# A change to a kernel

A Trainium2 kernel in raw Bass. Each change is traced through the code before it is run; then its result is given, and at the end why.

## The inputs

From the reference program:

~~~python
kernel_name = 'mk_adj_preln_d1_adj_r2_5e1ae0'
~~~

The reference program's inputs, by name, type and shape:

~~~text
x: float32 [32, 256, 512]
adj: float32 [32, 256, 256]
L0_gnn_n2e_q_w: float32 [512, 512]
L0_gnn_n2e_q_b: float32 [512]
L0_gnn_n2e_k_w: float32 [512, 512]
L0_gnn_n2e_k_b: float32 [512]
L0_gnn_n2e_v_w: float32 [512, 512]
L0_gnn_n2e_v_b: float32 [512]
L0_gnn_e2n_q_w: float32 [512, 512]
L0_gnn_e2n_q_b: float32 [512]
L0_gnn_e2n_k_w: float32 [512, 512]
L0_gnn_e2n_k_b: float32 [512]
L0_gnn_e2n_v_w: float32 [512, 512]
L0_gnn_e2n_v_b: float32 [512]
L0_gnn_norm1_g: float32 [512]
L0_gnn_norm1_b: float32 [512]
L0_gnn_norm2_g: float32 [512]
L0_gnn_norm2_b: float32 [512]
L0_gnn_norm3_g: float32 [512]
L0_gnn_norm3_b: float32 [512]
L0_gnn_ffn_w1: float32 [2048, 512]
L0_gnn_ffn_b1: float32 [2048]
L0_gnn_ffn_w2: float32 [512, 2048]
L0_gnn_ffn_b2: float32 [512]
~~~

## The kernel

This version passes the check below. Parts that the changes do not touch are left out, as marked.

~~~python
from contextlib import ExitStack
import concourse.bass as bass
from concourse import mybir
F32 = mybir.dt.float32
F32R = mybir.dt.float32r
BF16 = mybir.dt.bfloat16
ALU = mybir.AluOpType
ACT = mybir.ActivationFunctionType
AX_X = mybir.AxisListType.X
P = 128
B, N, D, H = 32, 256, 512, 8
HD = D // H
FF = 4 * D
DC = D // P
NT = N // P
PAIRS = H // 2
FT = FF // P
ROWS = 4 * P
RT = ROWS // P
PASSES = B * N // ROWS
SCALE = HD ** -0.5
LN_EPS = 1e-5
MASKED = -1e30
GROUPS = 8
BN_S, BN_A = 6, 2
BLOCK = 32
ROW_STEP = 4 * D
QUAD = 4
QUADS = H // QUAD
SIDE_PIECES = [
# ... lines 31 to 45 stand in the diff
               ("g", 4), ("g", 5), ("g", 6), ("g", 7)]
SETUP_WEIGHTS = 6
WEIGHTS_AT_QUADS = {0: 6, 1: 7}
WEIGHTS_MID, WEIGHTS_END = (8, 9), (10, 11)
WEIGHTS_IN_QUADS = {0: 8, 1: 9}
W_PLACES = 6
COLUMN_VECTORS = ["n2e_q_b", "n2e_k_b", "e2n_q_b", "e2n_k_b", "norm1_g", "norm1_b"]
WEIGHTS = ["n2e_q_w", "n2e_k_w", "n2e_v_w", "e2n_q_w", "e2n_k_w", "e2n_v_w"]
def hold(engine, passed):
    engine.sem_inc(passed, 1)
class FeedWeights:
    PARTS = 8
    HALVES = 2 * PARTS
    SIZE = FF
    ORDER = [0, 2, 4, 6, 8, 9, 10, 1, 3, 11, 5, 7, 12, 13, 14, 15]
    FIRST = 4
    AT_QUADS_EDGES = {0: (0,), 1: (1, 2)}
    AT_QUADS_END = {1: (3,)}
    def __init__(self, nc, ctx, w1, w2):
        self.base = (nc.sbuf_base + 31) // 32 * 32
        self.region = ctx.enter_context(nc.sbuf_tensor("matrices", [P, 2 * self.PARTS * self.SIZE], F32R))
        assert nc.sbuf_base == self.base + 8 * self.PARTS * self.SIZE
        self.w1_dram, self.w2_dram = w1, w2
        self.staged = [ctx.enter_context(nc.semaphore(f"feed_staged{i}")) for i in range(4)]
        self.hi_ready = ctx.enter_context(nc.semaphore("feed_hi_ready"))
        self.lo_ready = ctx.enter_context(nc.semaphore("feed_lo_ready"))
    def place(self, i):
        if i < self.FIRST:
            return (1, 1) if i == 1 else (0, max(i, 1))
# ... lines 75 to 98 left out
class Half:
    def __init__(self, att, batch, par, pos, before=None, side=None, ahead=True, turn=None):
        self.att, self.batch, self.par, self.pos = att, batch, par, pos
        self.before, self.side, self.ahead, self.turn = before, side, ahead, turn
        self.head0 = pos * H
        self.slot = slot_of(att, batch)
        self.is_first = att == 1 and isinstance(batch, int) and batch == 0
        self.is_second = att == 1 and isinstance(batch, int) and batch == 1
        self.is_last = att == 2 and self.slot == 1
# ... lines 108 to 112 left out
        self.splits = END_SPLITS if self.is_before_last else LAST_SPLITS if self.is_last else \
            SECOND_SPLITS if self.is_second else SIDE_SPLITS
class Side:
    def __init__(self, att, batch, par):
        self.att, self.batch, self.par = att, batch, par
        self.slot = slot_of(att, batch)
# ... lines 119 to 125 left out
        self.late = self.index in (2, 2 * B - 1)
# ... lines 127 to 130 left out
def first_half(k, par, before=True, side=True, ahead=True):
# ... lines 132 to 141 left out
    return Half(2, B - 1, 1, 2 * B - 1, before=end, ahead=False)
def at_least(engine, semaphore, value):
    if isinstance(value, int) and value <= 0:
        return
    engine.wait_ge(semaphore, value)
class Rows:
    def __init__(self, nc, ctx):
        def sb(name, shape, dt=F32):
            return ctx.enter_context(nc.sbuf_tensor(name, shape, dt))
        def sem(name):
            return ctx.enter_context(nc.semaphore(name))
        start = nc.sbuf_base
        place = (nc.sbuf_base + 31) // 32 * 32
        self.z1 = sb("z1", [P, RT, D])
        assert nc.sbuf_base == place + 4 * RT * D
        self.rows = {1: nc.alloc_sbuf_tensor_at("rows1", [P, PAIRS, NT * P], F32, offset=place)}
        self.pe_again = nc.alloc_sbuf_tensor_at("pe_again", [P, NT, D], F32, offset=place + 4 * NT * D)
        place = (nc.sbuf_base + 31) // 32 * 32
        self.z_blocks = sb("z_blocks", [P, DC, ROWS])
        assert nc.sbuf_base == place + 4 * DC * ROWS
        self.blocks = nc.alloc_sbuf_tensor_at("blocks", [P, DC, N], F32, offset=place)
        self.turned = nc.alloc_sbuf_tensor_at("turned", [P, 2, N], F32, offset=place + 4 * DC * N)
        self.adj_raw = nc.alloc_sbuf_tensor_at("adj_raw", [P, NT, N], F32, offset=place + 4 * (DC + 2) * N)
        place = (nc.sbuf_base + 31) // 32 * 32
        self.z_t = sb("z_t", [P, DC, ROWS])
        assert nc.sbuf_base == place + 4 * DC * ROWS
        self.pe = [nc.alloc_sbuf_tensor_at(f"pe{i}", [P, NT, D], F32, offset=place + i * 4 * NT * D) for i in range(2)]
        place = (nc.sbuf_base + 31) // 32 * 32
        self.z_t_hi, self.z_t_lo = sb("z_t_hi", [P, DC, ROWS], F32R), sb("z_t_lo", [P, DC, ROWS], F32R)
# ... lines 171 to 176 stand in the diff
        self.row_stats, self.row_mv = sb("row_stats", [P, NT, BN_S]), sb("row_mv", [P, NT, BN_A])
        self.row_var, self.row_rstd = sb("row_var", [P, NT]), sb("row_rstd", [P, NT])
        self.gain2_c, self.bias2_c, self.b1_c = sb("gain2_c", [P, DC]), sb("bias2_c", [P, DC]), sb("b1_c", [P, FT])
# ... lines 180 to 185 stand in the diff
        self.s_res = sem("residual_added")
        self.s_row_stats = sem("row_stats_ready")
        self.s_row_var = sem("row_var_ready")
        self.s_row_rstd = sem("row_rstd_ready")
        self.s_ln = sem("rows_normalised")
        self.s_node = sem("node_stored")
        self.s_z_blocks = sem("z_blocks_loaded")
        self.s_z_turned = sem("z_turned")
        self.s_z_raw = sem("z_t_ready")
# ... lines 195 to 207 stand in the diff
            r = self.rows[h.slot][:, :, t * P:(t + 1) * P]
            pool.wait_ge(self.s_biased, NT * h.pos + t + 1)
            add = pool.tensor_tensor(r, r, src[:, t, :].rearrange("p (c n) -> p c n", c=PAIRS), ALU.add)
        add.then_inc(self.s_res, 1)
    def row_moments(self, dve, h):
        dve.wait_ge(self.s_res, h.pos + 1)
        for t in range(NT):
            dve.bn_stats(self.row_stats[:, t, :], self.rows[h.slot][:, :, t * P:(t + 1) * P]).then_inc(self.s_row_stats, 1)
        for t in range(NT):
            dve.wait_ge(self.s_row_stats, h.pos * 2 * NT + t + 1)
            hold(dve, self.s_passed["dve"])
            dve.bn_aggr(self.row_mv[:, t, :], self.row_stats[:, t, :]).then_inc(self.s_row_stats, 1)
        dve.wait_ge(self.s_row_stats, (h.pos + 1) * 2 * NT)
        dve.tensor_scalar(self.row_var[:, :], self.row_mv[:, :, 1], LN_EPS, None, ALU.add).then_inc(self.s_row_var, 1)
    def row_power(self, pool, h):
        pool.wait_ge(self.s_row_var, h.pos + 1)
        pool.tensor_tensor(self.row_rstd[:, :], self.row_var[:, :], self.neg_half[:, :], ALU.pow)\
            .then_inc(self.s_row_rstd, 1)
    def normalise(self, pool, h):
        pool.wait_ge(self.s_row_rstd, h.pos + 1)
        for t in range(NT):
            r = self.rows[h.slot][:, :, t * P:(t + 1) * P]
            last = pool.tensor_scalar(r, r, self.row_mv[:, t, 0:1], self.row_rstd[:, t:t + 1], ALU.subtract, ALU.mult)
        last.then_inc(self.s_ln, 1)
    def z_turn(self, dve, r, c):
        if c == 0:
            dve.wait_ge(self.s_z_blocks, (r + 1) * 16 * (P // BLOCK))
        dve.transpose(self.z_t[:, c, :], self.z_blocks[:, c, :]).then_inc(self.s_z_turned, 1)
    def z_raw(self, act, r, c):
# ... lines 237 to 245 left out
    def store_node(self, sp, half, node_rows):
        sp.wait_ge(self.s_ln, half.pos + 1)
        hold(sp, self.s_passed["sp"])
        for t in range(NT):
            sp.dma_start(node_rows[bass.ds(half.batch * N + t * P, P), :].rearrange("p (c n) -> p c n", c=PAIRS),
                         self.rows[half.slot][:, :, t * P:(t + 1) * P]).then_inc(self.s_node, 16)
        sp.wait_ge(self.s_node, (half.batch + 1) * 16 * NT)
        hold(sp, self.s_passed["sp"])
def attention_part(nc, x, adj, adj_t, w, columns, bv1_row, bv2_row, peeled_rows, node_rows, ff_columns, feed, late):
    with ExitStack() as ctx:
        def sb(name, shape, dt=F32):
            return ctx.enter_context(nc.sbuf_tensor(name, shape, dt))
        def ps(name):
            return ctx.enter_context(nc.psum_tensor(name, [P, 512], F32))
        def sem(name):
            return ctx.enter_context(nc.semaphore(name))
# ... lines 262 to 270 left out
        q_hi = {1: sb("q1_hi", [P, PAIRS, N], F32R), 2: late.qk[0]}
        q_lo = {1: sb("q1_lo", [P, PAIRS, N], F32R), 2: late.qk[1]}
        k_hi = {1: sb("k1_hi", [P, PAIRS, N], F32R), 2: late.qk[2]}
        k_lo = {1: sb("k1_lo", [P, PAIRS, N], F32R), 2: late.qk[3]}
        pe_t_hi, pe_t_lo = [], []
        for i in range(2):
            pe_t_hi.append(place(DC, N))
            pe_t_lo.append(place(DC, N))
        w_extra = [nc.alloc_sbuf_tensor_at(f"w_extra{i}", [P, CH, D], F32, offset=feed.base + 4 * (taken[0] + i * CH * D))
                   for i in range(2)]
        edge_t_hi, edge_t_lo = place(DC, N), place(DC, N)
        v_rows = {1: sb("v1", [P, NT, D]),
# ... lines 283 to 285 left out
        mask = {a: sb(f"mask{a}", [P, NT, N], BF16) for a in (1, 2)}
        probs, probs_t = sb("probs", [P, QUAD, NT, N]), sb("probs_t", [P, QUAD, NT, N])
        late.rows[2] = sb("rows2", [P, PAIRS, NT * P])
        rows, heads_ps, inv_sums, ident, neg_half = late.rows, late.heads_ps, late.inv_sums, late.ident, late.neg_half
        bv_row = {a: sb(f"bv{a}_row", [P, D]) for a in (1, 2)}
        col = {n: sb(f"{n}_col", [P, DC]) for n in COLUMN_VECTORS}
        neg_max = sb("neg_max", [P, QUAD, NT])
        sums = {a: sb(f"sums{a}", [P, NT, H]) for a in (1, 2)}
        x_stats, x_mv = sb("x_stats", [P, NT, BN_S]), sb("x_mv", [P, NT, BN_A])
        x_var, x_rstd, x_shift = (sb(n, [P, NT]) for n in ("x_var", "x_rstd", "x_shift"))
        bias_parts = sb("bias_parts", [P, 2 * DC])
        quad_ps = [ps(f"quad_ps{i}") for i in range(QUAD)]
# ... lines 298 to 331 left out
        s_probs_out = sem("probs_t_ready")
        s_pv, s_rows, s_inv, s_biased = late.s_pv, late.s_rows, late.s_inv, late.s_biased
# ... lines 334 to 336 left out
        edge_rows = nc.dram_tensor("edge_rows", [N, D], F32).ap()
        HALVES = 2 * len(WEIGHTS)
        stage = [rows[a][:, :, :].rearrange("p (c a) n -> p c (a n)", c=CH) for a in (1, 2)]
# ... lines 340 to 372 left out
        def _(sp):
            def load_x(batch, par):
                hold(sp, s_passed["sp"])
                sp.dma_start(pe[par][:, :, :], x[bass.ds(batch * N, N), :].rearrange(
                    "(t p) d -> p t d", p=P)).then_inc(s_x, 16)
            def load_adj(att, batch):
                src = adj_t if att == 1 else adj
                hold(sp, s_passed["sp"])
                sp.dma_start(adj_raw[:, :, :], src[bass.ds(batch * N, N), :].rearrange(
                    "(t p) n -> p t n", p=P)).then_inc(s_adj, 16)
            def store_pe(batch, par):
                sp.wait_ge(s_pe, batch + 1)
                hold(sp, s_passed["sp"])
                sp.dma_start(peeled_rows[bass.ds(batch * N, N), :].rearrange(
                    "(t p) d -> p t d", p=P), pe[par][:, :, :]).then_inc(s_pe_stored, 16)
            def load_blocks(side):
                if side.att == 1:
                    sp.wait_ge(s_pe_stored, (side.batch + 1) * 16)
                    src = peeled_rows[side.batch * N:(side.batch + 1) * N, :]
# ... lines 392 to 395 left out
                at_least(sp, s_b_lo, side.turned)
                hold(sp, s_passed["sp"])
                for b in range(P // BLOCK):
                    sp.dma_start(blocks[b * BLOCK:(b + 1) * BLOCK, :, :].rearrange("j c (a i) -> j c a i", i=BLOCK),
                                 src.rearrange("(a j) (c n) -> j c a n", j=BLOCK, c=DC)
                                 [:, :, :, b * BLOCK:(b + 1) * BLOCK]).then_inc(s_blocks, 16)
            def store_edge(half):
                sp.wait_ge(s_ln, half.pos + 1)
                hold(sp, s_passed["sp"])
                for t in range(NT):
                    sp.dma_start(edge_rows[t * P:(t + 1) * P, :].rearrange("p (c n) -> p c n", c=PAIRS),
                                 rows[half.slot][:, :, t * P:(t + 1) * P]).then_inc(s_edge_stored, 16)
# ... lines 408 to 423 left out
            def setup():
# ... lines 425 to 432 left out
                for a, src in ((1, bv1_row), (2, bv2_row)):
                    sp.dma_start(bv_row[a][:, :], src.to_broadcast([P, D])).then_inc(s_bv, 16)
# ... lines 435 to 445 left out
            def half(h):
                if h.att == 2:
# ... lines 448 to 457 left out
                    sp.dma_start(pe_again[:, :, :], peeled_rows[bass.ds(h.batch * N, N), :].rearrange(
                        "(t p) d -> p t d", p=P)).then_inc(s_pe_again, 16)
                    if h.ahead:
                        sp.wait_ge(s_res, h.before.pos + 1)
# ... lines 462 to 503 left out
            def load_z_blocks():
# ... lines 505 to 508 left out
                for b in range(P // BLOCK):
                    sp.dma_start(
                        late.z_blocks[b * BLOCK:(b + 1) * BLOCK, :, :].rearrange("j c (a i) -> j c a i", i=BLOCK),
                        node_rows[0:ROWS, :].rearrange("(a j) (c n) -> j c a n", j=BLOCK, c=DC)
                        [:, :, :, b * BLOCK:(b + 1) * BLOCK]).then_inc(late.s_z_blocks, 16)
# ... lines 514 to 517 left out
        def _(pool):
            def build_mask(att, batch, head0):
                number = mask_number(att, batch)
                pool.wait_ge(s_adj, (number + 1) * 16)
                at_least(pool, s_max, head0)
                hold(pool, s_passed["pool"])
                pool.tensor_scalar(mask[slot_of(att, batch)][:, :, :], adj_raw[:, :, :], 0.0, MASKED, ALU.is_le, ALU.mult)\
# ... lines 525 to 538 left out
            def bias_ahead(h):
                if h.att == 2:
                    pool.wait_ge(s_pe_again, (h.batch + 1) * 16)
                else:
                    pool.wait_ge(s_pe_stored, max(h.batch + 1, 2) * 16)
                    pool.wait_ge(s_max, h.head0 + 1)
# ... lines 545 to 551 left out
            def split_turned(side):
# ... lines 553 to 557 left out
                for j in range(2):
                    raw = blocks[:, 0:2, :] if j else turned[:, :, :]
                    s = (slice(None), slice(2 * j, 2 * j + 2), slice(None))
# ... lines 561 to 567 left out
            def half(h):
                if h.is_first:
                    build_mask(1, 1, 0)
                elif h.is_second:
                    build_mask(2, 0, h.head0)
                elif h.is_before_last:
                    build_mask(2, B - 1, H * (2 * B - 2))
                elif h.side is not None and not h.is_last:
                    if h.att == 2:
                        build_mask(1, h.batch + 2, h.head0)
                    else:
                        build_mask(2, h.batch - 1, h.head0)
# ... lines 580 to 597 left out
        def _(pe_eng):
            mm, tr = pe_eng.matmul, pe_eng.transpose
            def three(out, stat_hi, stat_lo, mov_hi, mov_lo, first, last):
                mm(out, stat_hi, mov_hi, start=first, stop=False)
                mm(out, stat_hi, mov_lo, start=False, stop=False)
                return mm(out, stat_lo, mov_hi, start=False, stop=last)
            def side_piece(side, j, c):
                m, bank = side.first + j, proj_ps[j % 2]
                last = None
                if j < 2:
                    if c == 0:
                        at_least(pe_eng, s_hi, side.first + 1 + j + 2 * side.late)
                        at_least(pe_eng, s_lo, low_parts(side.first + 1 + j + 2 * side.late))
# ... lines 611 to 616 left out
                    for t in range(NT):
                        src = pe[side.par][:, t, chunk * P:(chunk + 1) * P] if side.att == 1 else \
                            rows[slot_of(1, side.batch)][:, chunk, t * P:(t + 1) * P]
                        last = tr(bank[:, c * N + t * P:c * N + (t + 1) * P], src, ident[:, :])
# ... lines 621 to 623 left out
                if c == 0:
                    at_least(pe_eng, s_hi, m - 1)
                    at_least(pe_eng, s_lo, low_parts(m - 1))
# ... lines 627 to 629 left out
                if j < 6:
# ... lines 631 to 635 left out
                    for d in range(DC):
# ... lines 637 to 642 left out
                        last = three(bank[:, c * N:(c + 1) * N], w_hi[name][:, d, o:o + P], w_lo[name][:, d, o:o + P],
# ... lines 644 to 653 left out
            def scores(h, p):
# ... lines 655 to 657 left out
                    pe_eng.wait_ge(s_lo, low_parts(first + 6))
                if p % 2 == 0:
                    at_least(pe_eng, s_probs_out, h.head0 + 2 * p)
                for t in range(NT):
                    s = slice(t * P, (t + 1) * P)
                    for q, k in ((q_hi, k_hi), (q_hi, k_lo), (q_lo, k_hi)):
                        for a in range(2):
                            own, bank = slice(a * HD, (a + 1) * HD), quad_ps[2 * (p % 2) + a]
                            last = mm(bank[:, t * N:(t + 1) * N], q[h.slot][own, p, s], k[h.slot][own, p, :],
                                      start=q is q_hi and k is k_hi, stop=q is q_lo)
                last.then_inc(s_scores, 1)
            def transpose_probs(h, q, own):
                for p in (2 * q, 2 * q + 1):
                    if own:
                        pe_eng.wait_ge(s_first_rows, h.pos * PAIRS + p + 1)
                    else:
                        pe_eng.wait_ge(s_exp, h.head0 + 2 * p + 2)
                    for j in range(NT):
                        for t in range(NT):
                            for a in range(2):
                                u, half_rows = (2 * p + (a ^ own)) % QUAD, slice(a * HD, (a + 1) * HD)
                                first = j * N + t * P + a * HD
                                last = tr(quad_ps[u][:, first:first + HD],
                                          probs[half_rows, u, t, j * P:(j + 1) * P], ident[half_rows, half_rows])
                    if own:
                        last.then_inc(s_probs_t, 2)
                    else:
                        last.then_inc(s_first_rows, 1)
            def weigh_values(h, p):
# ... lines 687 to 702 stand in the diff
                raw = stage[at]
                if n in WEIGHTS_MID:
                    pe_eng.wait_ge(s_columns, 16 * len(COLUMN_VECTORS))
                    pe_eng.wait_ge(s_lo, low_parts(side.first + 3))
                    for o in range(DC):
                        for c in range(CH):
                            d = CH * (n % 2) + c
                            last = mm(proj_ps[0][:, (n % 2) * DC + o:(n % 2) * DC + o + 1], raw[:, c, o * P:(o + 1) * P],
                                      col["norm1_b"][:, d:d + 1], start=c == 0, stop=c == CH - 1)
                else:
                    pe_eng.wait_ge(s_b_bcast, 1)
                    pe_eng.wait_ge(s_lo, low_parts(side.first + 4))
                    for c in range(CH):
                        d = CH * (n % 2) + c
                        last = mm(proj_ps[1][:, :], b_across[:, d * P:(d + 1) * P], raw[:, c, :],
                                  start=d == 0, stop=d == DC - 1)
                last.then_inc(s_w_bias, 1)
            def setup():
                pe_eng.wait_ge(s_consts, 2)
                side = Side(1, 0, 0)
                for what, n in SETUP_ORDER:
                    if what == "g":
                        if n in (2, 3, 6):
                            pe_eng.wait_ge(s_w_hi, {2: 2, 3: 4, 6: 6}[n])
                            pe_eng.wait_ge(s_w_lo, {2: 2, 3: 4, 6: 6}[n])
                        side_piece(side, n, 0)
                        side_piece(side, n, 1)
            def project(side):
                if side.batch == 0:
# ... lines 732 to 741 left out
            def half(h):
                for q in range(QUADS):
# ... lines 744 to 767 left out
        def _(act):
            def project_hi(side, j):
# ... lines 770 to 777 left out
                if j < 6:
                    kind, pair0 = side.projection(j)
                    for c in range(2):
                        src, ch = bank[:, c * N:(c + 1) * N], pair0 + c
                        dst = k_hi if kind == "k" else q_hi
                        name = ("n2e_" if side.att == 1 else "e2n_") + kind + "_b"
                        last = act.activation(dst[side.slot][:, ch, :], src, ACT.Identity, bias=col[name][:, ch:ch + 1])
                    last.then_inc(s_hi, 1)
                else:
                    t = j - 6
                    act.activation(v_rows[side.slot][:, t, :], bank[:, :], ACT.Copy).then_inc(s_hi, 1)
            def exps(h, u):
                act.wait_ge(s_max, h.head0 + u + 1)
                at_least(act, s_probs_t, h.head0 + u - u % QUAD)
                for t in range(NT):
                    last = act.activation(probs[:, u % QUAD, t, :], quad_ps[u % QUAD][:, t * N:(t + 1) * N], ACT.Exp,
                                          bias=neg_max[:, u % QUAD, t:t + 1], scale=-1.0,
                                          accum_out=sums[h.slot][:, t, u:u + 1])
                last.then_inc(s_exp, 1)
            def probs_out(h, u):
                act.wait_ge(s_probs_t, h.head0 + u + 1)
                at_least(act, s_pv, h.head0 + u - u % QUAD)
                act.activation(probs_t[:, u % QUAD, :, :].rearrange("p t n -> p (t n)"), quad_ps[u % QUAD][:, :],
                               ACT.Copy).then_inc(s_probs_out, 1)
# ... lines 802 to 832 left out
                at, loads = feed.place(i)
                act.wait_ge(feed.staged[at], 16 * loads)
                act.activation(feed.half(feed.ORDER[i], 0), feed_stage[at], ACT.Copy).then_inc(feed.hi_ready, 1)
            def project(side):
                if side.batch == 0:
                    act.wait_ge(s_biases, 2)
                for j in FIRST_EDGES_SPLITS if side.batch == 0 else BETWEEN_SPLITS:
                    project_hi(side, j)
                    if side.batch == 0 and j == 1:
                        for n in WEIGHTS_END:
                            weight_hi(n)
                    if side.batch == 0 and j == 5:
                        x_relu(2, 0)
            def side_splits(h, q, place):
                if h.side is not None:
                    for j in h.splits[q][place]:
                        project_hi(h.side, j)
            def half(h):
                for q in range(QUADS):
                    if q == 0 and h.own_turn:
                        for j in range(2):
                            project_hi(h.side, j)
                    for u in range(q * QUAD, (q + 1) * QUAD):
                        exps(h, u)
                    side_splits(h, q, 0)
                    for u in range(q * QUAD, (q + 1) * QUAD):
                        probs_out(h, u)
                    if q == 0 and h.att == 1 and h.ahead:
                        x_relu(h.batch + 1, 1 - h.par)
# ... lines 862 to 867 stand in the diff
                        for c in range(DC):
                            late.z_raw(act, 0, c)
                    if h.is_before_last and q in feed.AT_QUADS_END:
                        for i in feed.AT_QUADS_END[q]:
                            feed_hi(i)
                    if h.is_last_edges:
                        for i in feed.AT_QUADS_EDGES[q]:
                            feed_hi(i)
            def drain(h):
                pass
            schedule(setup, project, half, drain)
        @block.vector
        def _(dve):
            def project_lo(side, j):
                m, bank = side.first + j, proj_ps[j % 2]
                if j < 2:
                    dve.wait_ge(s_t_hi, side.turned + j + 1)
                    hi, lo = (pe_t_hi[side.par], pe_t_lo[side.par]) if side.att == 1 else (edge_t_hi, edge_t_lo)
                    s = (slice(None), slice(2 * j, 2 * j + 2), slice(None))
                    dve.tensor_tensor(lo[s].rearrange("p c n -> p (c n)"), bank[:, :],
                                      hi[s].rearrange("p c n -> p (c n)").bitcast(F32), ALU.subtract).then_inc(s_t_lo, 1)
                    return
                if j > 5:
                    return
                dve.wait_ge(s_hi, m + 1)
                kind, pair0 = side.projection(j)
                for c in range(2):
                    src, ch = bank[:, c * N:(c + 1) * N], pair0 + c
                    hi, lo = (k_hi, k_lo) if kind == "k" else (q_hi, q_lo)
                    name = ("n2e_" if side.att == 1 else "e2n_") + kind + "_b"
                    last = dve.scalar_tensor_tensor(lo[side.slot][:, ch, :], src, col[name][:, ch:ch + 1],
                                                    hi[side.slot][:, ch, :].bitcast(F32), ALU.add, ALU.subtract)
                last.then_inc(s_lo, 1)
            def maxima(h, u):
                if u == 0:
                    dve.wait_ge(s_mask, mask_number(h.att, h.batch) + 1)
                if u % 2 == 0:
                    dve.wait_ge(s_scores, h.pos * PAIRS + u // 2 + 1)
                for t in range(NT):
                    s = quad_ps[u % QUAD][:, t * N:(t + 1) * N]
                    last = dve.tensor_tensor_reduce(s, s, mask[h.slot][:, t, :], -SCALE, 3e38, ALU.add, ALU.min,
                                                    neg_max[:, u % QUAD, t:t + 1])
                last.then_inc(s_max, 1)
            def inverse_sums(h, q):
                dve.wait_ge(s_exp, h.head0 + (q + 1) * QUAD)
                own = slice(q * QUAD, (q + 1) * QUAD)
                dve.reciprocal(inv_sums[:, :, own], sums[h.slot][:, :, own]).then_inc(s_inv, 1)
# ... lines 915 to 924 left out
            def x_shifts(batch):
                dve.wait_ge(s_x_rstd, batch + 1)
                dve.scalar_tensor_tensor(x_shift[:, :], x_mv[:, :, 0], -1.0, x_rstd[:, :], ALU.mult, ALU.mult)\
                    .then_inc(s_x_shift, 1)
            def turn_blocks(side):
                dve.wait_ge(s_blocks, (side.turned // 2 + 1) * 16 * (P // BLOCK))
# ... lines 931 to 936 left out
            def weight_lo(n):
                name, at = WEIGHTS[n // 2], w_place(n)[0]
                dve.wait_ge(s_w_hi, n + 1)
                if n < HALVES - 4:
                    s = (slice(None), slice(CH * (n % 2), CH * (n % 2) + CH), slice(None))
                    last = dve.tensor_tensor(w_lo[name][s], stage[at], w_hi[name][s].bitcast(F32), ALU.subtract)
                else:
                    for c in range(CH):
                        d = CH * (n % 2) + c
                        last = dve.scalar_tensor_tensor(w_lo[name][:, d, :], stage[at][:, c, :], col["norm1_g"][:, d:d + 1],
                                                        w_hi[name][:, d, :].bitcast(F32), ALU.mult, ALU.subtract)
                last.then_inc(s_w_lo, 1)
            def setup():
# ... lines 950 to 962 left out
                for c in range(DC):
                    last = dve.tensor_copy(b_across[:, c * P:(c + 1) * P], col["norm1_b"][:, c:c + 1].to_broadcast([P, P]))
# ... lines 965 to 978 left out
            def feed_lo(i):
                m, at = feed.ORDER[i], feed.place(i)[0]
                dve.wait_ge(feed.hi_ready, i + 1)
                dve.tensor_tensor(feed.half(m, 1), feed_stage[at], feed.half(m, 0).bitcast(F32), ALU.subtract)\
                    .then_inc(feed.lo_ready, 1)
            def project(side):
                for j in FIRST_EDGES_SPLITS if side.batch == 0 else BETWEEN_SPLITS:
                    project_lo(side, j)
                    if side.batch == 0 and j == 1:
                        for n in WEIGHTS_END:
                            weight_lo(n)
                    if side.batch == B - 1:
                        dve.wait_ge(feed.lo_ready, feed.FIRST)
                        for c in (0, 1) if j == BETWEEN_SPLITS[0] else (2, 3):
                            late.z_turn(dve, 0, c)
                    if side.batch == 0 and j == 1:
                        x_moments(2, 0)
                    if side.batch == 0 and j == 4:
                        x_shifts(2)
            def side_splits(h, q, place):
                if h.side is not None:
                    for j in h.splits[q][place]:
                        project_lo(h.side, j)
            def half(h):
                for q in range(QUADS):
                    if q == 0 and h.own_turn:
                        for j in range(2):
                            project_lo(h.side, j)
                    for u in range(q * QUAD, (q + 1) * QUAD):
# ... lines 1008 to 1013 stand in the diff
                    if q == 1 and h.att == 1 and h.turn is not None:
# ... lines 1015 to 1026 stand in the diff
                    if h.is_second:
# ... lines 1028 to 1033 stand in the diff
                        turn_blocks(h.turn)
                    if h.is_before_last and q in feed.AT_QUADS_END:
                        for i in feed.AT_QUADS_END[q]:
                            feed_lo(i)
# ... lines 1038 to 1043 stand in the diff
def feed_forward_part(nc, x, node_rows, feed, late, row_vectors, out):
    with ExitStack() as ctx:
        def sb(name, shape, dt=F32):
            return ctx.enter_context(nc.sbuf_tensor(name, shape, dt))
        def ps(name):
            return ctx.enter_context(nc.psum_tensor(name, [P, 512], F32))
        def sem(name):
            return ctx.enter_context(nc.semaphore(name))
        z = [sb("z0", [P, RT, D]), late.z1]
        xr = [sb(f"xr{i}", [P, RT, D]) for i in range(2)]
        z_blocks, z_t_hi, z_t_lo = late.z_blocks, late.z_t_hi, late.z_t_lo
        hid = [sb(f"hid{i}", [P, ROWS]) for i in range(2)]
        hid_hi = [sb(f"hid_hi{i}", [P, ROWS], F32R) for i in range(2)]
        hid_lo = [sb(f"hid_lo{i}", [P, ROWS], F32R) for i in range(2)]
        gain2, bias2, gain3, bias3, b2_row = (sb(n, [P, D]) for n in ("gain2", "bias2", "gain3", "bias3", "b2_row"))
        gain2_c, bias2_c, b1_c = late.gain2_c, late.bias2_c, late.b1_c
        neg_half2 = sb("neg_half2", [P, RT])
        stats, mv = sb("stats", [P, RT, BN_S]), sb("mv", [P, RT, BN_A])
        var, rstd, shift = sb("var", [P, RT]), sb("rstd", [P, RT]), sb("shift", [P, RT])
        last_rows = last_half(None)
        feed_stage = [xr[1][:, 2 * i:2 * i + 2, :] for i in range(2)]
        hid_ps = [ps(f"hid_ps{i}") for i in range(2)]
        out_ps = [ps(f"out_ps{i}") for i in range(RT)]
        f_passed = {e: sem(f"ff_passed_{e}") for e in ("sp", "dve")}
        f_vec = sem("ff_rows_loaded")
        f_const = sem("ff_constants")
        f_b2 = sem("ff_b2_ready")
        f_z = [sem(f"z_loaded{i}") for i in range(2)]
        f_x = [sem(f"x_again_loaded{i}") for i in range(2)]
        f_blocks = late.s_z_blocks
# ... lines 1074 to 1108 left out
        def _(sp):
# ... lines 1110 to 1113 left out
            def load_blocks(r):
                hold(sp, f_passed["sp"])
                for b in range(P // BLOCK):
                    sp.dma_start(
                        z_blocks[b * BLOCK:(b + 1) * BLOCK, :, :].rearrange("j c (a i) -> j c a i", i=BLOCK),
                        node_rows[bass.ds(r * ROWS, ROWS), :].rearrange("(a j) (c n) -> j c a n", j=BLOCK, c=DC)
                        [:, :, :, b * BLOCK:(b + 1) * BLOCK]).then_inc(f_blocks, 16)
# ... lines 1121 to 1126 left out
            def setup():
# ... lines 1128 to 1131 left out
                for dst, src in zip((gain2, bias2, gain3, bias3, b2_row), row_vectors):
                    sp.dma_start(dst[:, :], src.to_broadcast([P, D])).then_inc(f_vec, 16)
            def do_pass(r, par, i, last=False):
                if not last:
# ... lines 1136 to 1146 left out
                    if isinstance(r, int) and r == 0:
# ... lines 1148 to 1150 left out
                        late.store_node(sp, last_rows, node_rows)
# ... lines 1152 to 1165 left out
        def _(pool):
# ... lines 1167 to 1172 left out
            def finish(r, par):
                for t in range(RT):
                    pool.wait_ge(f_norm, r * RT + t + 1)
                    pool.tensor_tensor(z[par][:, t, :], z[par][:, t, :], gain3[:, :], ALU.mult).then_inc(f_gain, 1)
# ... lines 1177 to 1186 left out
            def do_pass(r, par, i, last=False):
                if isinstance(r, int) and r == 0:
                    late.residual(pool, last_rows, late.pe_again)
                    late.row_power(pool, last_rows)
                    late.normalise(pool, last_rows)
# ... lines 1192 to 1198 left out
                for t in range(RT):
                    pool.tensor_tensor(z[par][:, t, :], z[par][:, t, :], gain2[:, :], ALU.mult).then_inc(f_node_step, 1)
# ... lines 1201 to 1204 left out
                if last:
                    tile_power(0)
                    tile_power(1)
                    for t in range(BY_POOL):
                        pool.wait_ge(l_norm, t + 1)
                        pool.tensor_tensor(z[par][:, t, :], z[par][:, t, :], gain3[:, :], ALU.mult).then_inc(l_scaled, 1)
# ... lines 1211 to 1218 left out
        def _(pe_eng):
            mm, tr = pe_eng.matmul, pe_eng.transpose
            def hidden(r, f):
# ... lines 1222 to 1225 left out
                for d in range(DC):
# ... lines 1227 to 1232 left out
                    mm(o, feed.w1(0, d, f), z_t_hi[:, d, :], start=d == 0, stop=False)
                    mm(o, feed.w1(0, d, f), z_t_lo[:, d, :], start=False, stop=False)
                    last = mm(o, feed.w1(1, d, f), z_t_hi[:, d, :], start=False, stop=d == DC - 1)
                last.then_inc(f_hid_ps, 1)
            def outcome(r, f):
# ... lines 1238 to 1243 left out
                for t in range(RT):
                    if f == 0 and not (isinstance(r, int) and r == 0):
                        pe_eng.wait_ge(f_sum, (r - 1) * RT + t + 1)
                    s = slice(t * P, (t + 1) * P)
                    o = out_ps[t][:, :]
                    mm(o, hid_hi[f % 2][:, s], feed.w2(0, f), start=f == 0, stop=False)
                    mm(o, hid_hi[f % 2][:, s], feed.w2(1, f), start=False, stop=False)
                    last = mm(o, hid_lo[f % 2][:, s], feed.w2(0, f), start=False, stop=f == FT - 1)
# ... lines 1252 to 1294 left out
        def _(dve):
# ... lines 1296 to 1331 left out
            def normalise(r, par):
                dve.wait_ge(f_rstd, r + 1)
                for t in range(RT):
                    dve.tensor_scalar(z[par][:, t, :], z[par][:, t, :], mv[:, t, 0:1], rstd[:, t:t + 1],
                                      ALU.subtract, ALU.mult).then_inc(f_norm, 1)
# ... lines 1337 to 1343 left out
            def finish(r, par):
# ... lines 1345 to 1351 left out
                    dve.tensor_scalar(var[:, t:t + 1], mv[:, t, 1:2], LN_EPS, None, ALU.add).then_inc(l_var, 1)
                def tile_shift(t):
                    dve.wait_ge(l_rstd, t + 1)
                    dve.scalar_tensor_tensor(shift[:, t:t + 1], mv[:, t, 0:1], -1.0, rstd[:, t:t + 1], ALU.mult, ALU.mult)\
                        .then_inc(l_shift, 1)
                def tile_gain(t):
                    dve.wait_ge(l_mv, t + 1)
                    dve.scalar_tensor_tensor(z[par][:, t, :], z[par][:, t, :], mv[:, t, 0:1], gain3[:, :],
                                             ALU.subtract, ALU.mult).then_inc(l_gain, 1)
                def tile_out(t):
                    dve.wait_ge(l_rstd, t + 1)
                    dve.scalar_tensor_tensor(xr[par][:, t, :], z[par][:, t, :], rstd[:, t:t + 1], xr[par][:, t, :],
                                             ALU.mult, ALU.add).then_inc(l_final[t], 1)
                for t in range(RT):
                    sum_of(r, par, t)
                    tile_stats(t)
                    tile_var(t)
                    if t == BY_POOL:
                        for u in range(BY_POOL):
                            tile_shift(u)
                for t in range(BY_POOL, RT):
                    tile_gain(t)
                for t in range(BY_POOL, RT):
                    dve.wait_ge(l_gain, t - BY_POOL + 1)
                    tile_out(t)
            def do_pass(r, par, i, last=False):
                for f in range(FT):
                    split(r, f)
                    if isinstance(r, int) and r == 0:
# ... lines 1381 to 1388 stand in the diff
                        if f == 1:
                            moments(r - 1, 1 - par)
                            spread(r - 1)
                        if f == 3:
                            normalise(r - 1, 1 - par)
                    if not last and f >= FT - DC - 2 and f < FT - 2:
                        late.z_turn(dve, r + 1, f - (FT - DC - 2))
                if not last:
                    for c in range(DC):
                        rows_split(r + 1, c)
                if last:
                    finish(r, par)
                else:
                    sums(r, par)
            schedule(setup, do_pass, dve.Fori)
def build(nc, x, adj, adj_t, w, columns, bv1_row, bv2_row, peeled_rows, node_rows, w1, w2, gain2_col,
          bias2_col, b1_col, row_vectors, out):
    with ExitStack() as ctx:
        feed = FeedWeights(nc, ctx, w1, w2)
        late = Rows(nc, ctx)
        attention_part(nc, x, adj, adj_t, w, columns, bv1_row, bv2_row, peeled_rows, node_rows,
                       (gain2_col, bias2_col, b1_col), feed, late)
        feed_forward_part(nc, x, node_rows, feed, late, row_vectors, out)
def kernel(**inputs):
    import numpy as np
    import concourse.bacc as bacc
    from concourse.bass_utils import run_bass_kernel_spmd
    nc = bacc.Bacc("TRN2", target_bir_lowering=False, num_devices=1, dynamic_dma_scratch_size=1024)
    arrays = {}
# ... lines 1418 to 1427 left out
    x = given("x", np.asarray(inputs["x"]).reshape(B * N, D))
    a = np.asarray(inputs["adj"])
    adj = given("adj", a.reshape(B * N, N))
    adj_t = given("adj_t", a.transpose(0, 2, 1).reshape(B * N, N))
# ... lines 1432 to 1438 left out
    pe_rows = nc.dram_tensor("pe_rows", [B * N, D], F32).ap()
    node_rows = nc.dram_tensor("node_rows", [B * N, D], F32).ap()
    out = nc.dram_tensor("out", [B * N, D], F32, kind="ExternalOutput").ap()
# ... lines 1442 to 1444 left out
    return r.results[0]["out"].reshape(B, N, D)
~~~

## The check

Each version is built for the chip and then run in the instruction-level simulator with its race detector on. The run must end, and the outputs must be finite and agree with the reference within bounds. A version can fail by a data race, a semaphore race, a deadlock, NaN or inf, wrong values, a read of memory that it has not written, or a refusal by the build. The simulator fills memory that was never written with NaN and refuses most reads of bytes that still belong to an earlier tile.

## Change 1, to the kernel above

~~~diff
--- before.py
+++ after.py
@@ -31,15 +31,15 @@
     ([(2, 0), (2, 1), (3, 0)], [(3, 1), (4, 0), (4, 1)]),
     ([(5, 0), (5, 1), (6, 0)], [(6, 1), (7, 0), (7, 1)]),
 ]
-SIDE_SPLITS = [([2], [3, 4]), ([5], [6, 7])]
+SIDE_SPLITS = [([2], [3], [4]), ([5], [6, 7], [])]
 SECOND_PIECES = [([(2, 0), (2, 1), (3, 0)], [(3, 1)]), ([], [])]
-SECOND_SPLITS = [([2], [3]), ([], [])]
+SECOND_SPLITS = [([2], [3], []), ([], [], [])]
 FIRST_EDGES_PIECES = [(j, c) for j in (0, 1, 4, 5, 6, 7) for c in range(2)]
 FIRST_EDGES_SPLITS = [0, 1, 4, 5, 6, 7]
 END_PIECES = [([(2, 0), (2, 1), (3, 0)], [(3, 1)]), ([], [(0, 0), (0, 1), (1, 0), (1, 1)])]
-END_SPLITS = [([2], [3]), ([], [0, 1])]
+END_SPLITS = [([2], [3], []), ([], [0, 1], [])]
 LAST_PIECES = [([(6, 1), (7, 0), (7, 1)], []), ([], [])]
-LAST_SPLITS = [([6, 7], []), ([], [])]
+LAST_SPLITS = [([6, 7], [], []), ([], [], [])]
 BETWEEN_PIECES, BETWEEN_SPLITS = [(4, 0), (4, 1), (5, 0), (5, 1), (6, 0)], [4, 5]
 TURNS = [(0, 0), (0, 1), (1, 0), (1, 1)]
 SETUP_ORDER = [("w", 0), ("w", 1), ("g", 0), ("g", 1), ("w", 2), ("w", 3), ("g", 2), ("w", 4), ("g", 3), ("w", 5),
@@ -171,6 +171,7 @@
         assert nc.sbuf_base == place + 8 * DC * ROWS
         self.qk = [nc.alloc_sbuf_tensor_at(n, [P, PAIRS, N], F32R, offset=place + i * 4 * PAIRS * N)
                    for i, n in enumerate(("q2_hi", "q2_lo", "k2_hi", "k2_lo"))]
+        self.heads_b = sb("heads_b", [P, 2, N])
         self.ident = sb("ident", [P, P])
         self.neg_half = sb("neg_half", [P, NT])
         self.inv_sums = sb("inv_sums", [P, NT, H])
@@ -180,6 +181,7 @@
         sb("between", [P, (nc.sbuf_base - start) % ROW_STEP and (ROW_STEP - (nc.sbuf_base - start) % ROW_STEP) // 4])
         self.heads_ps = [ctx.enter_context(nc.psum_tensor(f"heads_ps{i}", [P, 512], F32)) for i in range(2)]
         self.s_pv = sem("values_weighted")
+        self.s_heads_b = sem("heads_blocks_turned")
         self.s_rows = sem("rows_ready")
         self.s_inv = sem("inv_sums_ready")
         self.s_biased = sem("residual_biased")
@@ -195,13 +197,22 @@
         self.s_z_hi = sem("z_t_hi_ready")
         self.s_z_lo = sem("z_t_lo_ready")
         self.s_passed = {"sp": sem("rows_passed_sp"), "dve": sem("rows_passed_dve")}
-    def head_rows(self, dve, h, p):
-        dve.wait_ge(self.s_inv, h.pos * QUADS + p // 2 + 1)
+    def heads_turn(self, dve, h, p):
         dve.wait_ge(self.s_pv, h.head0 + 2 * p + 2)
-        dve.tensor_tensor(self.rows[h.slot][:, p, :].rearrange("p (t a d) -> p t a d", t=NT, a=2),
-                          self.heads_ps[p % 2][:, 0:NT * P].rearrange("p (t a d) -> p t a d", t=NT, a=2),
-                          self.inv_sums[:, :, 2 * p:2 * p + 2].unsqueeze(3).to_broadcast([P, NT, 2, HD]), ALU.mult)\
-            .then_inc(self.s_rows, 1)
+        dve.transpose(self.heads_b[:, p % 2, :], self.heads_ps[p % 2][:, 0:N]).then_inc(self.s_heads_b, 1)
+    def head_rows(self, dve, h, q):
+        dve.wait_ge(self.s_inv, h.pos * QUADS + q + 1)
+        dve.wait_ge(self.s_heads_b, h.pos * PAIRS + 2 * q + 2)
+        blocks_of = self.heads_b[:, :, :].rearrange("p c (t b e) -> p c t b e", t=NT, b=P // BLOCK)
+        rows_of = self.rows[h.slot][:, 2 * q:2 * q + 2, :].rearrange("p c (t g e) -> p c t g e", t=NT, g=P // BLOCK)
+        inv_of = self.inv_sums[:, :, q * QUAD:(q + 1) * QUAD].rearrange("p t (c a) -> p c t a", a=2)
+        for b in range(P // BLOCK):
+            tokens = slice(b * BLOCK, (b + 1) * BLOCK)
+            for g in range(P // BLOCK):
+                last = dve.tensor_tensor(rows_of[tokens, :, :, g, :], blocks_of[g * BLOCK:(g + 1) * BLOCK, :, :, b, :],
+                                         inv_of[tokens, :, :, g // 2].unsqueeze(3).to_broadcast([BLOCK, 2, NT, BLOCK]),
+                                         ALU.mult)
+        last.then_inc(self.s_rows, 2)
     def residual(self, pool, h, src):
         pool.wait_ge(self.s_rows, (h.pos + 1) * PAIRS)
         for t in range(NT):
@@ -687,16 +698,14 @@
                 if p == 0:
                     first = Side(h.att, h.batch, h.par).first
                     pe_eng.wait_ge(s_hi, first + GROUPS)
-                at_least(pe_eng, s_rows, h.pos * PAIRS + p - 1)
-                for a in range(2):
-                    u = 2 * p + a
-                    pe_eng.wait_ge(s_probs_out, h.head0 + u + 1)
-                    for t in range(NT):
-                        out = heads_ps[p % 2][:, t * P + a * HD:t * P + (a + 1) * HD]
-                        for j in range(NT):
-                            last = mm(out, probs_t[:, u % QUAD, j, t * P:(t + 1) * P],
-                                      v_rows[h.slot][:, j, u * HD:(u + 1) * HD], start=j == 0, stop=j == NT - 1)
-                    last.then_inc(s_pv, 1)
+                at_least(pe_eng, late.s_heads_b, h.pos * PAIRS + p - 1)
+                pe_eng.wait_ge(s_probs_out, h.head0 + 2 * p + 2)
+                for j in range(NT):
+                    for a in range(2):
+                        u = 2 * p + a
+                        last = mm(heads_ps[p % 2][a * HD:(a + 1) * HD, 0:N], v_rows[h.slot][:, j, u * HD:(u + 1) * HD],
+                                  probs_t[:, u % QUAD, j, :], start=j == 0, stop=j == NT - 1)
+                last.then_inc(s_pv, 2)
             def bias_product(side, n):
                 at, loads = w_place(n)
                 pe_eng.wait_ge(s_stage[at], 16 * loads)
@@ -862,6 +871,7 @@
                     side_splits(h, q, 1)
                     if h.is_second:
                         weight_hi(WEIGHTS_IN_QUADS[q])
+                    side_splits(h, q, 2)
                     if h.is_first:
                         weight_hi(WEIGHTS_AT_QUADS[q])
                     if h.is_last and q == 0:
@@ -1008,6 +1018,7 @@
                         maxima(h, u)
                     ended = h if q else h.before
                     if ended is not None:
+                        late.heads_turn(dve, ended, (2 * q - 1) % PAIRS)
                         inverse_sums(ended, (q - 1) % QUADS)
                     if q == 0 and h.att == 1 and h.ahead:
                         x_shifts(h.batch + 1)
@@ -1015,12 +1026,11 @@
                         turn_blocks(h.turn)
                     if q == 1 and h.att == 2 and h.ahead:
                         x_moments(h.batch + 3, 1 - h.par)
-                    side_splits(h, q, 0)
                     if ended is not None:
                         if q and h.att == 2 and not h.is_last:
                             dve.wait_ge(s_pe_again, (h.batch + 1) * 16)
-                        for p in ((2 * q - 2) % PAIRS, (2 * q - 1) % PAIRS):
-                            late.head_rows(dve, ended, p)
+                        late.head_rows(dve, ended, (q - 1) % QUADS)
+                    side_splits(h, q, 0)
                     side_splits(h, q, 1)
                     if q == 0 and h.before is not None:
                         late.row_moments(dve, h.before)
@@ -1028,6 +1038,7 @@
                         weight_lo(WEIGHTS_IN_QUADS[q])
                     if h.is_second and q == 1:
                         biases()
+                    side_splits(h, q, 2)
                     if h.is_first:
                         weight_lo(WEIGHTS_AT_QUADS[q])
                     if q == QUADS - 1 and h.att == 2 and h.turn is not None:
@@ -1038,6 +1049,7 @@
                     if h.is_last_edges:
                         for i in feed.AT_QUADS_EDGES[q]:
                             feed_lo(i)
+                    late.heads_turn(dve, h, 2 * q)
             def drain(h):
                 inverse_sums(h, QUADS - 1)
             schedule(setup, project, half, drain)
@@ -1381,8 +1393,8 @@
                         if feed.FIRST + f < feed.HALVES:
                             feed_lo(feed.FIRST + f)
                         if f == 1:
-                            late.head_rows(dve, last_rows, PAIRS - 2)
-                            late.head_rows(dve, last_rows, PAIRS - 1)
+                            late.heads_turn(dve, last_rows, PAIRS - 1)
+                            late.head_rows(dve, last_rows, QUADS - 1)
                         if f == 3:
                             late.row_moments(dve, last_rows)
                     else:
~~~

### Trace

1. Hunks in order.
 - Split tables: the `*_SPLITS` tuples gain a third place. SIDE moves `4` there, and `[6, 7]` stays in place 1.
 - `Rows`: adds `heads_b` [P, 2, N] (2 KiB per partition) and semaphore `s_heads_b`.
 - `heads_turn` is new, and `head_rows` now takes a quad: 16 products of [32, 2, NT, 32], and `s_rows` +2.
 - `weigh_values`: V is stationary, probs_t moving, output transposed, wait on `s_heads_b`, `s_pv` +2.
 - ACT half: `side_splits(h, q, 2)` added.
 - DVE half: `heads_turn(ended, ...)` before `inverse_sums`; `head_rows` before place 0; place 2 after `biases()`; `heads_turn(h, 2 * q)` at the end.
 - Feed-forward, f == 1: one turn, then one `head_rows`.

2. Split tables. On ACT, places 1 and 2 give `[3]`, `[4]`, then at q=1 `[6, 7]`, `[]`. Projection order stays 2,3,4,5,6,7, so `s_hi` counts hold. Only `weight_hi` under `is_second` stands between, and that half has empty place 2. DVE keeps 2,3,4,5, so `s_lo` counts hold. Every tuple has three entries, so index 2 exists everywhere.

3. Weighing arithmetic. Old: out[i, d] = sum over k of probs_t[k, i]·v[k, d]. New: stationary `v_rows[...][:, j, u*HD:(u+1)*HD]` is [128, 64], moving `probs_t[:, u % QUAD, j, :]` is [128, 256], output [64, 256]. This is out[d, i], with the same j sum. The 256 fp32 columns are half a bank.

4. Do the interleaved groups clear one another? The order is (j0,a0) start, (j0,a1) start, (j1,a0), (j1,a1). a=0 writes partitions 0-63 and a=1 writes 64-127 of one bank. The Trainium skill's PSUM page makes the zero region bank × written quadrants, with groups in different quadrants independent. The second start leaves the first group's bits alone. The output starts at 0 and 64, both legal column tiles. The last matmul carries `s_pv` +2; the tensor engine page says matmuls complete in order, so both halves are covered.

5. Transpose and layout. VectorE turns 32×32 blocks: heads_b[32g+r, c, 32k+e] = heads_ps[32g+e, 32k+r]. Token is 32k+r with k = 4t+b, and dim is 32g+e. `blocks_of[g..., :, :, b, :]` has dims (c, t, e) on partitions r. The destination `rows_of[tokens, :, :, g, :]` writes token 32b+r, column t*128+32g+e, matching the old `(t a d)` with a = g//2. `inv_of` at (c, t, a) takes head 4q+2c+a, equal to u = 2p+a with p = 2q+c. For b=2, g=3, t=1, c=0: block 6 gives tokens 192-223, dims 96-127, head a=1. Shapes agree at [32, 2, 2, 32], and all 4×4 combinations are covered.

6. Is the transpose's source legal and written? VectorE may read fp32 PSUM; one tensor input; destination is SBUF. Columns 0:N over all 128 partitions come from a=0 and a=1, so no unwritten byte is read.

7. Quadrants of the products. `blocks_of[g * BLOCK:...]` starts at partition 32g and `inv_of[tokens, ...]` at 32b, both in SBUF. Is that allowed where g ≠ b? The Trainium skill's VectorE page says the vendor's compiler back end refuses such a `tensor_tensor`, and describes a hang condition on silicon. The code builds with `target_bir_lowering=False`; no printed line shows whether that refusal is in this build's path.
 Hang model, by hand: after (b, g), R is g. The next product has first input at g+1, or at 0 after g=3, so it differs from R and is held. A held instruction follows every mismatched one: (3,2) is followed by (3,3), whose input 3 differs from 2, and (3,3) is itself matched. So no pair is exposed. The hang closes on the inner g loop; refusal stays a risk.

8. `s_heads_b` counts. Per half the turns run 0 (end of q=0), 1 (after maxima of q=1), 2 (end of q=1), 3 (next half's q=0). `head_rows(h, 0)` waits pos*4+2 and `head_rows(h, 1)` waits pos*4+4, both already issued. `(2 * q - 1) % PAIRS` is 1 at q=1 and 3 at q=0, and `(q - 1) % QUADS` is 0 and 1. Feed-forward issues turn 3, then quad 1, for the last half; turn 2 was issued in that half.

9. Bank reuse. PE for p waits pos*PAIRS + p - 1. p=2 needs one turn of this half, the reader of bank 0. For p=0 it needs pos*4-1, the previous half's turn 2, and for p=1 pos*4, its turn 3. Each is the bank's last reader. First half: -1 and 0 return at once. No PE write meets a VectorE read in one bank.

10. `heads_b` reuse and RAW. Turn 2 writes place 0 after `head_rows(h, 0)` read it, on the same FIFO engine. Each read waits on `s_heads_b`. `inv_sums` is read after `s_inv`, and `inverse_sums` precedes `head_rows` in both places, the last in `drain`.

11. `s_pv` and `s_rows` consumers. `probs_out` waits head0 + u - u%4, a multiple of 4, met after two pairs at +2. Turns wait head0+2p+2. Residual waits (pos+1)*PAIRS: two `head_rows` at +2 give 4. The increment is on the sixteenth product; VectorE is FIFO, so the others precede it.

12. Does moving `head_rows` ahead of place 0 lose an order on `rows`? At q=0 it completes the earlier half's own rows. At q=1 for att 2 the `s_pe_again` wait stays before it. For att 1 with `SIDE_SPLITS` only projection 5 moved behind; 2, 3 and 4 are already done in q=0. No printed reader depends on 5.

13. Could `heads_turn(h, 2 * q)` hang? It waits for PV of pair 2q before VectorE starts the next quad's maxima. That PV itself needs only `s_probs_out`, V projections and an older turn. At q=0, it must not sit behind transposes of quad 1, which need those maxima. At q=1 before a `project`, it must not sit behind scores needing that project's low parts. The PE order in `half` and `project` is left out, so no cycle is shown. The last half's PV(2) needs only ACT's copies and an older turn.

14. Space. `heads_b` adds 2048 bytes, exactly ROW_STEP, so the `between` pad keeps its size. The full total cannot be formed. `feed.base` and aliased buffers allocated around other places do not change in extent.

15. Weighing up. Layout, counts, banks and partitions close on printed lines. Riskiest access: the cross-quadrant `tensor_tensor`, whose hang closes on the g loop changing the first input's quadrant each time; a build refusal is its open form. Second is the early turn wait against the unseen PE order. The forecast is a pass.

Verdict before the run: it passes the check (chance of passing: 66 in 100).

### Result

The version failed with a data race.

~~~text
RaceCondition: Single-core race (core 0)
WRITE(heads_b) without proper synchronization with prior op READ(heads_b) which is DVE instruction #5540, but this WRITE is only synchronized with DVE instructions through #5539.
Prior Instruction I-32997 : DVE TensorTensor wait:S[heads_blocks_turned]>=250 out=[dt.float32@rows2_set:[[1024, 32], [128, 4], [1, 32]]] in=[dt.float32@heads_b_set:[[512, 32], [128, 4], [1, 32]], dt.float32@inv_sums_set:[[16, 32], [2, 2], [8, 2], [0, 32]]] op=AluOpType.mult 
Current Instruction I-33020 : DVE StreamTranspose wait:S[values_weighted]>=502 out=[dt.float32@heads_b_set:[[512, 128], [1, 256]]] in=[dt.float32@heads_ps0_set:[[512, 128], [1, 256]]]  update:S[heads_blocks_turned]++1
~~~

## Trying a fix

The prior read is a product of `head_rows`: its wait 250 is `h.pos * PAIRS + 2 * q + 2` at pos 62, q 0. The write is `heads_turn`: its wait 502 is 62 * 8 + 2p + 2, so p is 2, and it overwrites place 0. The change set this off with `late.heads_turn(dve, h, 2 * q)`, which waits only on `s_pv`. PE's weighing waits for an older turn, not for the products, so nothing ties the turn to #5540. Queue order, on which step 10 relied, does not suffice. Ordinary halves are likely covered through PE waiting on projection 5's `s_lo`; `END_SPLITS` has no projection 5. A repair needs completed products before each overwrite. `s_rows` already counts them, and a wait inside `heads_turn` serves both places and all its call sites.

~~~diff
--- before.py
+++ after.py
@@ -199,4 +199,5 @@
         self.s_passed = {"sp": sem("rows_passed_sp"), "dve": sem("rows_passed_dve")}
     def heads_turn(self, dve, h, p):
+        at_least(dve, self.s_rows, h.pos * PAIRS + p - p % 2)
         dve.wait_ge(self.s_pv, h.head0 + 2 * p + 2)
         dve.transpose(self.heads_b[:, p % 2, :], self.heads_ps[p % 2][:, 0:N]).then_inc(self.s_heads_b, 1)
~~~

Turns 0 and 1 now wait for 4 * pos, and turns 2 and 3 for 4 * pos + 2. Each count comes from `head_rows` calls issued earlier on VectorE, so the wait cannot block itself, and later increments follow it. At pos 62 the reported turn waits for 250, which includes the sixteenth product. No space is added. The remaining risk is another fault in the last half or the feed-forward part, which the run had not yet reached. A pass is expected. Chance of passing: 84 in 100.

The patched version passed the check.

The run confirms that the added wait on `s_rows` closes the race for the check; the patched version was not run on a chip. That projection 5 shields ordinary halves stays a guess at left-out lines. The patch cures the fault for the check, giving up only that a turn may issue before the products that last read its place complete. A wait on `s_rows` in `weigh_values` might serve too, but PE's order in `half` is left out, so that it cannot block is not shown.

## Why change 1 failed

The rule that decides is the checker's: queue order within VectorE is not an order between a read and a later overwrite; a wait or an explicit drain on the engine, at or before the overwriting instruction, must imply that the read completed. The message shows it: the write is synchronized only through #5539, one instruction short of the read.

Before the change there was no `heads_b`. The products read `heads_ps` directly, and PE waited on `s_rows` before it refilled a bank.

On the chip the turn likely comes after the reads all the same (not run). The Trainium skill's VectorE pages give one in-order queue and a model of held instructions: the last product writes from partition 96, so the next instruction writing SBUF from partition 0 is held until all earlier ones finish.

On a chip. Only the checker objects to this; by the code and the pages no harm to the result on a chip follows (not run).

The trace in hindsight. Step 10 went wrong. It found the exact pair, "Turn 2 writes place 0 after `head_rows(h, 0)` read it", and closed it with "on the same FIFO engine". That took issue order for an order the checker accepts, without looking for a wait that joins the two.

The printed code showed the gap. `s_rows`, the only semaphore the products raise, had lost its wait in `weigh_values`, and the only printed wait on it left was `residual`'s, at (pos + 1)·4. The kernel also waits within one engine elsewhere: `row_moments` has VectorE wait on its own `s_row_stats`.

Step 9 covered the PSUM banks and is right, but it protects `heads_ps`, not `heads_b`. Step 12's "No printed reader depends on 5" is too wide if it is taken to include PE: for `j` of 7 the printed wait `low_parts(m - 1)` in `side_piece` is `low_parts(side.first + 6)`, the same count that `scores` waits for. The reported race does not rest on it.

Step 7's worry about a build refusal did not come about: the failing version reached the simulator, and the patched version, with the same products, passed.

To carry over. When a change adds an SBUF staging buffer written and read by the same VectorE stream, check reuse too: a wait or an explicit drain on that engine, at or before the overwriting instruction, must imply that the earlier reads completed, since this checker does not accept queue order alone.
